# A change to a kernel

A Trainium2 kernel in raw Bass. Each change is traced through the code before it is run; then its result is given, and at the end why.

## The inputs

From the reference program:

~~~python
kernel_name = 'mk_macaron_d1_jaxref_r4_9f8d67'
~~~

The reference program's inputs, by name, type and shape:

~~~text
L0_attn_x: float32 [1, 4096, 256]
L0_attn_Wq: float32 [256, 256]
L0_attn_bq: float32 [256]
L0_attn_Wk: float32 [256, 256]
L0_attn_bk: float32 [256]
L0_attn_Wv: float32 [256, 256]
L0_attn_bv: float32 [256]
L0_attn_Wo: float32 [256, 256]
L0_attn_bo: float32 [256]
L0_ffn_router_weight: float32 [256, 8]
L0_ffn_gate_up_proj: float32 [8, 256, 512]
L0_ffn_gate_up_proj_bias: float32 [8, 512]
L0_ffn_down_proj: float32 [8, 256, 256]
L0_ffn_down_proj_bias: float32 [8, 256]
~~~

## The kernel

This version passes the check below. Parts that the changes do not touch are left out, as marked.

~~~python
from contextlib import ExitStack
import concourse.bass as bass
from concourse import mybir
ALU = mybir.AluOpType
ACT = mybir.ActivationFunctionType
AX = mybir.AxisListType
F32 = mybir.dt.float32
F32R = mybir.dt.float32r
BF16 = mybir.dt.bfloat16
I32 = mybir.dt.int32
U32 = mybir.dt.uint32
P = 128
T, H = 4096, 256
NT = T // P
NG = NT // 2
KC = H // P
E, I = 8, 256
# ... lines 18 to 22 left out
NS = T * TOPK // P + E
NP = NS // 2
FULL = T * TOPK // P + E - 1
RING = 4
# ... lines 27 to 32 left out
GLU_LIMIT = 6.9999536
MASKED = -3.0e38
SKIP = 16384.0
WEIGHTS_AT = {2: 0, 5: 1, 8: 2, 11: 3, 14: 4}
LOADS_AT = {5: 2, 8: 3, 11: 4, 14: 5}
C_ID, C_UP, C_BLK = 0, P, 2 * P
C_COS = 3 * P
C_SIN = C_COS + NT
C_P = C_SIN + NT * ROT
C_EPS = C_P + 2
C_E = C_EPS + 1
NCONST = C_E + E
NB = H
Q32, Q64 = 32, 64
# ... lines 47 to 52 stand in the diff
def repeat(eng, count, body):
    body(0)
    with eng.Fori(1, count) as it:
        body(it)
def stages(eng, step):
    for g in range(4):
        step(g, g, 0)
    with eng.Fori(1, NG // 4 - 1) as it:
        for j in range(4):
            step(it * 4 + j, j, it)
    for g in range(NG - 4, NG):
        step(g, g % 4, g // 4)
class Steps:
    def __init__(self, eng, sem, passed):
        self.eng, self.sem, self.passed, self.n, self.done_in_body = eng, sem, passed, 0, 0
    def hold(self):
        self.eng.sem_inc(self.passed, 1)
    def mark(self, ins):
        self.n = self.n + 1
        self.done_in_body += 1
        ins.then_inc(self.sem, 1)
        return self.n
    def need(self, n):
        self.eng.wait_ge(self.sem, n)
    def done(self, ins):
        self.need(self.mark(ins))
# ... lines 79 to 98 left out
def build(nc, x, Wq, bq, Wk, bk, Wv, bv, Wo, bo, Wr, Wup, bup, Wdn, bdn, consts, out):
# ... lines 100 to 102 left out
    def sem(name):
        return ctx.enter_context(nc.semaphore(name))
    def scratch(name, shape, dt=F32):
        return nc.dram_tensor(name, shape, dt).ap()
    with ctx:
# ... lines 108 to 119 left out
        xT = [sb(f"xT_{h}", [P, 2, 2, KC, P], F32R) for h in ("hi", "lo")]
# ... lines 121 to 131 left out
        slot_gate = sb("slot_gate", [P, RING, 2], F32)
# ... lines 133 to 140 left out
        ps = ctx.enter_context(nc.psum_tensor("ps", [P, 8, 512], F32))
        ident = cst[:, C_ID:C_ID + P]
        def area(at, *shape, dt=F32):
# ... lines 144 to 146 left out
            words = n // 2 if dt is BF16 else n
            assert at + words <= WORK
            v = work[:, at:at + words]
            if dt is not F32:
# ... lines 151 to 166 left out
        xg = area(0, RING, 2, H + 1)
# ... lines 168 to 170 left out
        ysb = area(4616, RING, 2, H)
# ... lines 172 to 189 left out
        pick = area(7104, NT)
        qin = area(3136, 4, 2, H)
        iint = area(6208, 256, dt=I32)
        bstage = area(2304, NB)
        x_loaded = [sem(f"x_loaded{c}") for c in range(4)]
        consts_loaded = sem("consts_loaded")
        router_loaded = sem("router_loaded")
        out_w_loaded = sem("out_w_loaded")
        raw_loaded = [sem(f"raw_loaded{b}") for b in range(2)]
        raw_hi = sem("raw_hi")
        raw_lo = sem("raw_lo")
        folded = sem("folded")
        up_hi = sem("up_hi")
        qk_loaded, qk_folded, qk_hi, qk_lo = sem("qk_loaded"), sem("qk_folded"), sem("qk_hi"), sem("qk_lo")
# ... lines 204 to 210 stand in the diff
        pool_step = sem("pool_step")
        pool_passed = sem("pool_passed")
        dve_passed = sem("dve_passed")
        class Norm:
            def __init__(self, n):
                s = self.s = lambda name: sem(f"{name}{n}")
                self.var, self.sd, self.norm_in, self.xn = s("var"), s("sd"), s("norm_in"), s("xn")
                self.x_T, self.x_hi, self.x_lo = s("x_T"), s("x_hi"), s("x_lo")
        class Layer(Norm):
            def __init__(self, n):
                super().__init__(n)
                s = self.s
                self.xn_stored = [s(f"xn_stored_{j}") for j in range(2 if n else 4)]
                self.xn_T, self.xn_Tsb = s("xn_T"), s("xn_Tsb")
# ... lines 225 to 229 left out
                self.hot_used, self.routed = s("hot_used"), s("routed")
                self.ones_in = s("ones_in")
                self.gathered = [s(f"gathered_{k}") for k in range(RING)]
                self.scattered = [s(f"scattered_{k}") for k in range(RING)]
                self.gu, self.glu, self.act = s("gu"), s("glu"), s("act")
                self.a_T, self.a_hi, self.a_lo = s("a_T"), s("a_hi"), s("a_lo")
                self.y_ps, self.y_sb = s("y_ps"), s("y_sb")
                self.y_loaded = [s(f"y_loaded_{j}") for j in range(4 if n else 2)]
                self.y_used = s("y_used")
        L = [Layer(0), Layer(1)]
        A = Norm(2)
        qk_ps, qk_sb, rot_parts, rot_done = sem("qk_ps"), sem("qk_sb"), sem("rot_parts"), sem("rot_done")
        xn_hi, xn_lo, rot_cos = sem("xn_hi"), sem("xn_lo"), sem("rot_cos")
        k_hi, k_lo, g_used = sem("k_hi"), sem("k_lo"), sem("g_used")
        q_stored = [sem("q_stored_a"), sem("q_stored_b")]
        q_loaded = [sem(f"q_loaded_{j}") for j in range(4)]
        mid_pe, mid_dve, m_hi, m_lo = sem("mid_pe"), sem("mid_dve"), sem("m_hi"), sem("m_lo")
        q_T, q_hi, q_lo, o_ps, x_done = sem("q_T"), sem("q_hi"), sem("q_lo"), sem("o_ps"), sem("x_done")
        out_stored = sem("out_stored")
        block = ctx.enter_context(nc.Block())
        x_v = x.rearrange("b (p i) h -> p (b i) h", p=P)
        out_v = out.rearrange("b (p i) h -> p (b i) h", p=P)
        xn_v = [d.rearrange("(p i) h -> p i h", p=P) for d in xn_dram]
# ... lines 253 to 258 stand in the diff
                    area(w, 2, QK, NS * 2, dt=BF16).rearrange("p v k (j r) -> p v k j r", r=2))
        @block.sync
        def _(sp):
            sp.dma_start(cst[:, :], consts).then_inc(consts_loaded, 16)
            def load_x(c):
                sp.dma_start(xs[:, 8 * c:8 * c + 8, :], x_v[:, 8 * c:8 * c + 8, :]).then_inc(x_loaded[c], 16)
            load_x(0)
            load_x(1)
            def load_raw(e, b):
                sp.dma_start(raw[:, b, 0:KC * F].rearrange("p (c f) -> p c f", c=KC),
                             Wup[bass.ds(e, 1)].rearrange("a (c p) f -> p (a c) f", p=P)).then_inc(raw_loaded[b], 16)
                sp.dma_start(first_row[:, b, :], Wup[bass.ds(e, 1), 0:1, :].rearrange("a r f -> (a r) f").to_broadcast(
                    [P, F])).then_inc(raw_loaded[b], 16)
                sp.dma_start(up_bias[:, b, :], bup[bass.ds(e, 1)]).then_inc(raw_loaded[b], 16)
                sp.dma_start(raw[:, b, KC * F:KC * (F + H)].rearrange("p (c f) -> p c f", c=KC),
                             Wdn[bass.ds(e, 1)].rearrange("a (c p) f -> p (a c) f", p=P)).then_inc(raw_loaded[b], 16)
            load_raw(0, 0)
            load_x(2)
            load_raw(1, 1)
            load_x(3)
            def load_folded(dst, w, w_bias, loaded):
                sp.dma_start(dst[:, 1, :], w[P:2 * P, :]).then_inc(loaded, 16)
                sp.dma_start(dst[1:P, 0, :], w[1:P, :]).then_inc(loaded, 16)
                sp.dma_start(dst[0:1, 0, :], w_bias.rearrange("(a o) -> a o", a=1)).then_inc(loaded, 16)
            for g in range(NG):
                sp.wait_ge(L[0].xn, g + 1)
                sp.dma_start(pair(xn_v[0], g)[:, :, 0:H - 1], xn_f[g % 4][:, :, 1:H]).then_inc(L[0].xn_stored[g % 4], 16)
                if g in LOADS_AT:
                    sp.wait_ge(raw_lo, LOADS_AT[g] - 1)
                    load_raw(LOADS_AT[g], LOADS_AT[g] % 2)
# ... lines 289 to 295 stand in the diff
            sp.dma_start(first_row[:, 1, 0:H], Wv[0:1, :].to_broadcast([P, H])).then_inc(qk_loaded, 16)
            def wait_scattered(n):
                for k in range(RING):
                    sp.wait_ge(L[n].scattered[k], 16 * sum(halves(s) for s in range(k, NP, RING)))
            wait_scattered(0)
            for b in range(2):
                sp.dma_start(ybuf[:, b], pair(y_v[0], b)).then_inc(L[0].y_loaded[b], 16)
            sp.wait_ge(qk_lo, 1)
            load_folded(wv, Wv, bv, out_w_loaded)
            sp.dma_start(wo, Wo.rearrange("(c p) o -> p c o", p=P)).then_inc(out_w_loaded, 16)
            with sp.Fori(0, NG // 2 - 1) as it:
                for b in range(2):
                    g = it * 2 + b
                    sp.wait_ge(L[0].y_used, g + 1)
                    sp.dma_start(ybuf[:, b], pair(y_v[0], g + 2)).then_inc(L[0].y_loaded[b], 16)
            for b in range(2):
                sp.wait_ge(q_stored[b], 16 * (NG // 2))
            sp.wait_ge(g_used, NG)
            for j in range(4):
                sp.dma_start(qin[:, j], pair(q_dram, j)).then_inc(q_loaded[j], 16)
            with sp.Fori(0, NG // 4 - 1) as it:
                for j in range(4):
                    g = it * 4 + j
                    sp.wait_ge(q_T, g + 1)
                    sp.dma_start(qin[:, j], pair(q_dram, g + 4)).then_inc(q_loaded[j], 16)
            wait_scattered(1)
            for j in range(4):
                sp.dma_start(ybuf[:, j], pair(y_v[1], j)).then_inc(L[1].y_loaded[j], 16)
            def finish(g, j, more):
                sp.wait_ge(L[1].y_used, g + 1)
                if more:
                    sp.dma_start(ybuf[:, j], pair(y_v[1], g + 4)).then_inc(L[1].y_loaded[j], 16)
                sp.dma_start(pair(out_v, g), pair(xs, g)).then_inc(out_stored, 16)
            with sp.Fori(0, NG // 4 - 1) as it:
                for j in range(4):
                    finish(it * 4 + j, j, True)
            for j in range(4):
                finish(NG - 4 + j, j, False)
            sp.wait_ge(out_stored, 16 * NG)
        @block.gpsimd
        def _(pool):
            st = Steps(pool, pool_step, pool_passed)
            pool.dma_start(wr[:, :, :], Wr.rearrange("(c p) e -> p c e", p=P)).then_inc(router_loaded, 16)
            numbers_v = numbers[:, :].rearrange("p (n k) -> p n k", k=2)
            def make_iotas():
                for k, (dst, n, pattern, base) in enumerate((
                        (iotaS, P, [[1, P], [0, 2]], 0),
                        (iotaJ, NS, [[1, NS], [0, 2]], 0),
# ... lines 344 to 350 stand in the diff
                for a in range(KC):
                    for f in range(0, dst.shape[-1], H):
                        ins = nc.gpsimd.tensor_tensor(dst[:, a, f:f + H], src[:, a, f:f + H],
                                                      hi[:, a, f:f + H].bitcast(F32), ALU.subtract)
                return ins
            for e in range(E):
                b = e % 2
                pool.wait_ge(up_hi, 2 * e + 2)
                low(up_w[1][:, :, e, :], raw[:, b, 0:KC * F].rearrange("p (c f) -> p c f", c=KC), up_w[0][:, :, e, :])
                pool.wait_ge(raw_hi, e + 1)
                low(dn_w[1][:, :, e, :], raw[:, b, KC * F:KC * (F + H)].rearrange("p (c f) -> p c f", c=KC),
                    dn_w[0][:, :, e, :]).then_inc(raw_lo, 1)
            def experts(n):
                l = L[n]
                for stored in l.xn_stored:
                    pool.wait_ge(stored, 16 * (NG // len(l.xn_stored)))
                pool.wait_ge(l.gates_stored, 16)
                pool.wait_ge(l.hot_used, NQC)
                nc.gpsimd.memset(xg[:, :, :, 0:1], 1.0).then_inc(l.ones_in, 1)
                pool.wait_ge(l.routed, 1)
                def gather(s):
                    k = s % RING
# ... lines 373 to 383 stand in the diff
                                                oob_is_err=False).then_inc(l.scattered[k], 16)
                for s in range(RING):
# ... lines 386 to 392 stand in the diff
                for s in range(NP - 2, NP):
                    scatter(s)
            experts(0)
            pool.wait_ge(qk_hi, 1)
            low(qk_w[1], qk_raw, qk_w[0]).then_inc(qk_lo, 1)
            def first_pass(g, j, it):
                b = j % 2
                last = isinstance(g, int) and g >= NG - 2
                if not last:
                    v = qk[:, b].rearrange("p u (h j c) -> p u h j c", j=HD // 2, c=2)
                    pool.wait_ge(rot_cos, g + 1)
                    pool.wait_ge(rot_parts, g + 1)
                    r, i = v[:, :, :, 0:ROT, 0], v[:, :, :, 0:ROT, 1]
                    nc.gpsimd.tensor_tensor(r, r, rotr, ALU.subtract)
                    nc.gpsimd.tensor_tensor(i, i, roti, ALU.add).then_inc(rot_done, 1)
                pool.wait_ge(xn_hi, g + 1)
                for u in range(2):
                    ins = nc.gpsimd.tensor_tensor(xn1[1][:, b, u, 0:H], xn_a[:, j, u],
                                                  xn1[0][:, b, u, 0:H].bitcast(F32), ALU.subtract)
                ins.then_inc(xn_lo, 1)
                if not last:
                    pool.wait_ge(k_hi, g + 1)
                    for u in range(2):
                        ins = nc.gpsimd.tensor_tensor(aT[1][:, u].rearrange("p c k -> p (c k)"), qk[:, b, u, H:2 * H],
                                                      aT[0][:, u].rearrange("p c k -> p (c k)").bitcast(F32), ALU.subtract)
# ... lines 418 to 426 left out
        def _(act):
            def bias_row(e, b):
# ... lines 429 to 431 left out
                nc.scalar.activation(into[:, :, 0], rows[:, :, 0], ACT.Copy)
                nc.scalar.activation(into[:, :, 1], rows[:, :, 1], ACT.Copy, bias=1.0).then_inc(bias_in, 1)
            def high_up(e, b, c):
                act.wait_ge(bias_in, e + 1)
                nc.scalar.activation(up_w[0][:, c, e, :], raw[:, b, c * F:(c + 1) * F], ACT.Copy).then_inc(up_hi, 1)
            def high_down(e, b):
                nc.scalar.activation(dn_w[0][:, :, e, :], raw[:, b, KC * F:KC * (F + H)].rearrange("p (c f) -> p c f", c=KC),
                                     ACT.Copy).then_inc(raw_hi, 1)
# ... lines 440 to 465 left out
            def xn_out(l, n, g, b):
                act.wait_ge(l.xn_T, g + 1)
                if n == 1:
                    act.dma_start(pair(xn_v[n], g)[:, :, 0:H - 1], xn_r[:, b, :, 1:H]).then_inc(l.xn_stored[b], 16)
                nc.scalar.activation(xTf[:, b], ps[:, b, :].rearrange("p (u c t) -> p u c t", u=2, c=KC),
                                     ACT.Copy).then_inc(l.xn_Tsb, 1)
            def logits_out(l, g, b):
                act.wait_ge(l.logits, g + 1)
                nc.scalar.activation(pair(logit, g), ps[:, 6 + b, 0:2 * E].rearrange("p (u e) -> p u e", u=2),
                                     ACT.Copy).then_inc(l.logit_sb, 1)
            def norm_step(l, n, g, b, first=False):
                if n == 1 and not (isinstance(g, int) and g == NG - 1):
                    sqrt_var(l, 1 - b, g + 1)
                xn_out(l, n, g, b)
                if not first:
# ... lines 481 to 487 stand in the diff
            for g in range(NG):
                if g % 4 == 1 and g + 3 < NG:
                    span_sqrt(g // 4 + 1)
                if g + 1 < NG:
                    k = (g + 1) % 4
                    wait(act, L[0].xn_stored[k], 16 * ((g + 1) // 4))
                    span_normalise(g + 1)
                norm_step(L[0], 0, g, g % 2, first=g == 0)
                if g in WEIGHTS_AT:
                    e = WEIGHTS_AT[g]
                    bias_row(e, e % 2)
                    for c in range(KC):
                        high_up(e, e % 2, c)
                if g - 1 in WEIGHTS_AT:
# ... lines 502 to 510 left out
            def gates(n):
# ... lines 512 to 518 left out
                    high_parts(6)
                for ch in range(NQC):
                    act.wait_ge(l.hot_tile, ch + 1)
                    if ch >= 2:
                        act.wait_ge(l.hot_used, ch - 1)
                    _, ht, values = hot(ch % 2)
                    nc.scalar.activation(values[:, 1], ht, ACT.Copy, scale=cst[:, C_P:C_P + 1]).then_inc(l.hot_hi, 1)
                    if ch == 1:
                        act.wait_ge(l.names_T, 1)
                        nc.scalar.activation(expert[:, :], ps[0:1, 5, 0:NS], ACT.Copy).then_inc(l.names, 1)
                    if n == 0 and ch == 2:
                        bias_row(7, 1)
                    if n == 0 and ch in (3, 4):
                        high_up(7, 1, ch - 3)
# ... lines 533 to 540 stand in the diff
                def a_hi(s, b):
                    act.wait_ge(l.a_T, s + 1)
                    wait(act, l.y_ps, s - 1)
                    n = halves(s)
                    nc.scalar.activation(aTb[b][0][:, 0:n],
                                         ps[:, 6, :].rearrange("p (u c t) -> p u c t", u=2, c=KC)[:, 0:n], ACT.Copy).then_inc(l.a_hi, 1)
                def half_glu(s, b, u):
                    if u == 0:
                        wait(act, l.act, s - 1)
                    act.wait_ge(l.gu, s * 2 + u + 1)
                    nc.scalar.activation(glu[:, b, u, :],
                                         ps[:, 2 + 2 * b + u, :].rearrange("p (f c) -> p f c", c=2)[:, :, 0],
                                         ACT.Gelu_apprx_sigmoid).then_inc(l.glu, 1)
# ... lines 554 to 564 stand in the diff
                        x_hi(s + 1, 1 - b)
                    half_glu(s, b, 0)
                    if halves(s) == 2:
                        half_glu(s, b, 1)
# ... lines 569 to 575 stand in the diff
                def body(it):
                    for d in range(RING):
                        step(it * RING + 1 + d, d, it)
                body(0)
# ... lines 580 to 590 stand in the diff
            nc.scalar.activation(qk_w[0][:, :, :], qk_raw, ACT.Copy).then_inc(qk_hi, 1)
            def xT_high(g, b):
                act.wait_ge(A.x_T, g + 1)
                nc.scalar.activation(xT[0][:, b], ps[:, b, :].rearrange("p (u c t) -> p u c t", u=2, c=KC),
                                     ACT.Copy).then_inc(A.x_hi, 1)
            def qk_out(g, b, k):
                wait(act, q_stored[b], 16 * k)
                wait(act, k_lo, g - 1)
                for u in range(2):
                    act.wait_ge(qk_ps, g * 2 + u + 1)
                    ins = nc.scalar.activation(qk[:, b, u, :], ps[:, 2 + 2 * b + u, :], ACT.Copy)
                ins.then_inc(qk_sb, 1)
            def xn_high(g, j):
                wait(act, g_used, g - 1)
                nc.scalar.activation(xn1[0][:, j % 2, :, 0:H], xn_a[:, j], ACT.Copy).then_inc(xn_hi, 1)
            def scale_cos(g, b):
                act.wait_ge(qk_sb, g + 1)
                for u in range(2):
                    w = qk[:, b, u, :].rearrange("p (h j c) -> p h j c", j=HD // 2, c=2)
                    ins = nc.scalar.activation(w[:, :, 0, :], w[:, :, 0, :], ACT.Copy,
# ... lines 611 to 614 left out
            def k_high(g, b):
                act.wait_ge(rot_done, g + 1)
                wait(act, g_used, g)
                nc.scalar.activation(aT[0].rearrange("p u c k -> p u (c k)"), qk[:, b, :, H:2 * H],
                                     ACT.Copy).then_inc(k_hi, 1)
            def first_pass(g, j, it):
                b, static = j % 2, isinstance(g, int)
                if not (static and g >= NG):
                    wait(act, xn_lo, g - 3)
# ... lines 624 to 640 left out
            def q_high(g, b):
                act.wait_ge(q_T, g + 1)
                nc.scalar.activation(xT[0][:, b], ps[:, 2 + b, :].rearrange("p (u c t) -> p u c t", u=2, c=KC),
                                     ACT.Copy).then_inc(q_hi, 1)
# ... lines 645 to 647 left out
            nc.scalar.activation(qk_w[0][:, :, 0:H], ps[:, 4, :].rearrange("p (a o) -> p a o", a=KC),
                                 ACT.Copy).then_inc(m_hi, 1)
            q_high(2, 0)
            sqrt_var(L[1], 0, 0)
            def second_pass(g, j, it):
                b = j % 2
                static = isinstance(g, int)
# ... lines 655 to 662 left out
        def _(pe):
            def transpose4(bank, src, n=2):
                for u in range(n):
                    for c in range(KC):
                        k = (u * KC + c) * P
                        ins = nc.tensor.transpose(ps[:, bank, k:k + P], src[:, u, c * P:(c + 1) * P], ident)
# ... lines 669 to 679 left out
            def xn_transpose(l, g, j):
                pe.wait_ge(l.xn, g + 1)
                transpose4(j % 2, xn_r[:, j % 2] if l is L[1] else xn_f[j]).then_inc(l.xn_T, 1)
# ... lines 683 to 689 left out
            def layer_norm_loop(l):
                xn_transpose(l, 0, 0)
                def step(g, j, it):
                    if not (isinstance(g, int) and g == NG - 1):
# ... lines 694 to 696 left out
            def route(l):
# ... lines 698 to 703 left out
                for c in range(NQC):
# ... lines 705 to 713 left out
                    if c == 0:
                        pe.wait_ge(l.name_col, 1)
                        nc.tensor.matmul(ps[0:1, 5, 0:P], name_col[:, 0:1], ident, start=True,
                                         stop=True).then_inc(l.names_T, 1)
            def keep_running(count):
                for _ in range(count):
                    nc.tensor.transpose(ps[:, 4, 0:P], ident, ident)
            names = [[pe.alloc_register(f"expert_{k}{u}") for u in range(2)] for k in range(RING)]
            def experts(l):
                keep_running(50)
                pe.wait_ge(l.routed, 1)
                pe.wait_ge(raw_lo, E)
                pe.wait_ge(raw_hi, E)
                pe.wait_ge(l.ones_in, 1)
                def load_names(s, k):
                    pe.load(names[k], expert[0:1, bass.ds(s * 2, 2)])
# ... lines 730 to 740 stand in the diff
                                      up_w[1][:, c, bass.ds(e, 1), :], c == KC - 1, start=c == 0)
                    ins.then_inc(l.gu, 1)
                def a_transpose(s, b):
                    pe.wait_ge(l.act, s + 1)
                    wait(pe, l.a_lo, s)
# ... lines 746 to 754 stand in the diff
                                          dn_w[0][:, c, bass.ds(e[u], 1), :], dn_w[1][:, c, bass.ds(e[u], 1), :],
                                          c == KC - 1)
                    ins.then_inc(l.y_ps, 1)
                def step(s, d, it):
                    b, last = (1 + d) % 2, isinstance(s, int) and s + 1 >= NP
                    if not last:
                        x_transpose(s + 1, 1 - b, (d + 2) % RING, it + (d + 2) // RING)
                    e = named((d + 1) % RING)
                    up(s, b, 0, e[0])
                    if not last:
                        load_names(s + 1, (d + 2) % RING)
                    if halves(s) == 2:
                        up(s, b, 1, e[1])
                    a_transpose(s - 1, 1 - b)
                    if not (isinstance(s, int) and s < 2):
# ... lines 770 to 777 stand in the diff
                up(0, 0, 1, e[1])
                pe.wait_ge(bias_split, 1)
                def body(it):
# ... lines 781 to 791 stand in the diff
            def a_in(g, j):
                pe.wait_ge(A.xn, g + 1)
                transpose4(j % 2, xn_a[:, j]).then_inc(A.x_T, 1)
            def project(g, b):
                for u in range(2):
                    o = ps[:, 2 + 2 * b + u, :]
                    if u == 0:
                        pe.wait_ge(A.x_lo, g + 1)
                    for c in range(KC):
                        ins = product(o, xT[0][:, b, u, c, :], xT[1][:, b, u, c, :], qk_w[0][:, c, :], qk_w[1][:, c, :],
                                      c == KC - 1, start=c == 0)
                    ins.then_inc(qk_ps, 1)
            def key_sums(g, b, first=False, last=False):
                pe.wait_ge(xn_lo, g + 1)
# ... lines 806 to 815 left out
            def first_pass(g, j, it):
                static = isinstance(g, int)
# ... lines 818 to 821 left out
                if static and g == 0:
                    keep_running(12)
                if not (static and g < 3):
                    key_sums(g - 3, (j + 1) % 2, first=static and g == 3, last=static and g == NG + 2)
            keep_running(80)
# ... lines 827 to 847 left out
            def attend(g, b):
                for u in range(2):
                    o = ps[:, 4 + b, u * H:(u + 1) * H]
                    if u == 0:
                        wait(pe, x_done, g - 1)
# ... lines 853 to 855 left out
                    for a in range(KC):
                        ins = product(o, xT[0][:, b, u, a, :], xT[1][:, b, u, a, :], qk_w[0][:, a, 0:H],
# ... lines 858 to 864 left out
            def second_pass(g, j, it):
                b, static = j % 2, isinstance(g, int)
# ... lines 867 to 878 left out
        def _(dve):
# ... lines 880 to 886 left out
            def make_select():
                st.done(v.tensor_tensor(rows, ident[:, 0:E + 1], ident[:, Q32:Q32 + E + 1], ALU.add))
                st.done(v.tensor_tensor(rows, rows, ident[:, Q64:Q64 + E + 1], ALU.add))
                st.done(v.tensor_copy(select[:, :, :], rows[:, :, None].to_broadcast([P, E + 1, P])))
                st.done(v.tensor_scalar(not_first, cst[:, C_P:C_P + 1], 1.0, -1.0, ALU.min, ALU.mult))
            def split_biases():
                dve.wait_ge(bias_loaded, 16 * 6)
                st.done(v.tensor_copy(biases[:, :], bstage))
                st.done(v.tensor_tensor(bstage, bstage, biases[:, :], ALU.subtract))
                for q in (Q32, Q64):
                    st.done(v.tensor_copy(biases[q:q + 32, :], bstage[q:q + 32]))
                st.done(v.tensor_tensor(bstage[Q64:Q64 + 32], bstage[Q64:Q64 + 32], biases[Q64:Q64 + 32, :], ALU.subtract))
                v.tensor_copy(biases[Q64:Q64 + 32, :], bstage[Q64:Q64 + 32]).then_inc(bias_split, 1)
            def fold(e, b, k):
                dve.wait_ge(raw_loaded[b], 64 * (k + 1))
                w = raw[:, b, 0:KC * F].rearrange("p (c f) -> p c f", c=KC)
                v.tensor_tensor(w, w, first_row[:, b, None, :].to_broadcast([P, KC, F]), ALU.subtract).then_inc(folded, 1)
            def fold_rows(w, row):
                v.tensor_tensor(w[:, 1, :], w[:, 1, :], row, ALU.subtract)
# ... lines 906 to 919 left out
            def inverse(l, g, b):
                dve.wait_ge(l.sd, g + 1)
                return st.mark(v.reciprocal(small[:, 12 + 2 * b:14 + 2 * b], small[:, 8 + 2 * b:10 + 2 * b]))
            def normalise(l, dst, g, b, inverted):
                st.need(inverted)
                for u in range(2):
                    ins = v.tensor_scalar(dst[:, u, 0:H], xs[:, bass.ds(g * 2 + u, 1), :].rearrange("p a h -> p (a h)"),
                                          mv[b][u][:, 0:1], small[:, 12 + 2 * b + u:13 + 2 * b + u],
                                          ALU.subtract, ALU.mult)
                ins.then_inc(l.xn, 1)
            def scale_and_shift(l, g, b):
                wait(dve, l.xn, g - 1)
# ... lines 932 to 975 left out
            def span_shifts(c):
                dve.wait_ge(L[0].sd, c + 1)
                wait(dve, L[0].xn, 4 * (c - 1))
# ... lines 979 to 998 left out
            def route(n):
# ... lines 1000 to 1013 left out
                v.tensor_tensor(small[:, 16:16 + NT], top[:, 1, :], top[:, 0, :], ALU.subtract).then_inc(l.gap, 1)
# ... lines 1015 to 1056 left out
                st.done(v.tensor_copy(nam[:, 1, :], ps[:, 3, 0:NS]))
                st.done(v.scalar_tensor_tensor(out=nam[:, 1, :], in0=ps[:, 3, NS:2 * NS], scalar=float(NQ // 2),
                                               in1=nam[:, 1, :], op0=ALU.mult, op1=ALU.add))
                st.done(v.tensor_scalar(nam[:, 0, :], nam[:, 1, :], 0.0, SKIP, ALU.is_equal, ALU.mult))
                v.scalar_tensor_tensor(out=sidx[:, :], in0=nam[:, 1, :], scalar=-1.0, in1=nam[:, 0, :],
                                       op0=ALU.add, op1=ALU.add)
                st.done(v.tensor_scalar(gidx[:, :], nam[:, 1, :], -1.0, 0.0, ALU.add, ALU.max))
                st.done(v.tensor_single_scalar(gidx[:, :], gidx[:, :], 1, ALU.logical_shift_right))
                dve.wait_ge(l.names, 1)
                v.engine_nop().then_inc(l.routed, 1)
                st.done(v.tensor_single_scalar(parity[:, :], sidx[:, :], 1, ALU.bitwise_and))
                st.done(v.tensor_copy(second[:, :], parity[:, :]))
                st.done(v.tensor_scalar(sign[:, :], second[:, :], -1.0, 0.5, ALU.mult, ALU.add))
                st.done(v.tensor_scalar(second[:, :], second[:, :], 0.5, None, ALU.mult))
# ... lines 1071 to 1083 stand in the diff
                def a_lo(s, b):
                    dve.wait_ge(l.a_hi, s + 1)
                    n = halves(s)
                    v.tensor_tensor(aTb[b][1][:, 0:n],
                                    ps[:, 6, :].rearrange("p (u c t) -> p u c t", u=2, c=KC)[:, 0:n],
                                    aTb[b][0][:, 0:n].bitcast(F32), ALU.subtract).then_inc(l.a_lo, 1)
                def clip(s, b, u):
                    if u == 0:
                        wait(dve, l.act, s)
                    dve.wait_ge(l.glu, s * 2 + u + 1)
                    return v.tensor_scalar(upv[:, u, :],
                                           ps[:, 2 + 2 * b + u, :].rearrange("p (f c) -> p f c", c=2)[:, :, 1],
                                           1.0 - LIMIT, 1.0 + LIMIT, ALU.max, ALU.min)
                def activate(s, b, between=None):
                    n = halves(s)
                    ins = clip(s, b, 0)
                    if between is not None:
                        between()
                    if n == 2:
                        ins = clip(s, b, 1)
# ... lines 1104 to 1111 stand in the diff
                        x_lo(s + 1, 1 - b, (d + 2) % RING)
                    activate(s, b)
                    a_lo(s - 1, 1 - b)
                def body(it):
                    for d in range(RING):
                        step(it * RING + 1 + d, d)
                st.loop((NP - 1) // RING, RING, body)
# ... lines 1119 to 1126 stand in the diff
                def add(c):
                    return v.tensor_tensor(pair(xs, g), pair(xs, g), ybuf[:, j, :, c, :], ALU.add)
                first = st.mark(add(0))
                if between is not None:
                    between()
                st.need(first)
                add(1).then_inc(l.y_used, 1)
            route(0)
            experts(L[0])
            def xT_low(g, b):
                dve.wait_ge(A.x_hi, g + 1)
                v.tensor_tensor(xT[1][:, b], ps[:, b, :].rearrange("p (u c t) -> p u c t", u=2, c=KC),
                                xT[0][:, b].bitcast(F32), ALU.subtract).then_inc(A.x_lo, 1)
            def rotate(g, b):
                dve.wait_ge(qk_sb, g + 1)
                wait(dve, rot_done, g)
# ... lines 1143 to 1147 left out
            def rotate_whole(g, b):
# ... lines 1149 to 1158 left out
                v.tensor_tensor(r, r, rotr, ALU.subtract)
                v.tensor_tensor(i, i, roti, ALU.add).then_inc(rot_done, 1)
            def key_low(g, b):
                dve.wait_ge(k_hi, g + 1)
                v.tensor_tensor(aT[1].rearrange("p u c k -> p u (c k)"), qk[:, b, :, H:2 * H],
                                aT[0].rearrange("p u c k -> p u (c k)").bitcast(F32), ALU.subtract).then_inc(k_lo, 1)
            def first_pass(g, j, it):
                b, static = j % 2, isinstance(g, int)
# ... lines 1167 to 1188 left out
            def q_low(g, b):
                dve.wait_ge(q_hi, g + 1)
                v.tensor_tensor(xT[1][:, b], ps[:, 2 + b, :].rearrange("p (u c t) -> p u c t", u=2, c=KC),
                                xT[0][:, b].bitcast(F32), ALU.subtract).then_inc(q_lo, 1)
# ... lines 1193 to 1200 left out
            v.tensor_tensor(qk_w[1][:, :, 0:H], ps[:, 4, :].rearrange("p (a o) -> p a o", a=KC),
                            qk_w[0][:, :, 0:H].bitcast(F32), ALU.subtract).then_inc(m_lo, 1)
# ... lines 1203 to 1209 left out
            def second_pass(g, j, it):
                b, static = j % 2, isinstance(g, int)
# ... lines 1212 to 1215 left out
                wait(dve, l1.xn_stored[b], 16 * k)
# ... lines 1217 to 1266 left out
~~~

## The check

Each version is built for the chip and then run in the instruction-level simulator with its race detector on. The run must end, and the outputs must be finite and agree with the reference within bounds. A version can fail by a data race, a semaphore race, a deadlock, NaN or inf, wrong values, a read of memory that it has not written, or a refusal by the build. The simulator fills memory that was never written with NaN and refuses most reads of bytes that still belong to an earlier tile.

## Change 1, to the kernel above

~~~diff
--- before.py
+++ after.py
@@ -47,6 +47,10 @@
 WORK = 8192
 def halves(s):
     return min(2, FULL - 2 * s) if isinstance(s, int) else 2
+def turned(s):
+    return s + 2
+def evicted(s, u):
+    return s + 1 if isinstance(s, int) and s < NP - 3 else NP - 3 + 2 * (s - NP + 3) + u + 1
 def wait(eng, sem, n):
     if not (isinstance(n, int) and n <= 0):
         eng.wait_ge(sem, n)
@@ -204,7 +208,7 @@
         bias_in = sem("bias_in")
         bias_loaded = sem("bias_loaded")
         bias_split = sem("bias_split")
-        bias_zeroed = sem("bias_zeroed")
+        first_tile_in = sem("first_tile_in")
         consts_made = sem("consts_made")
         iotas_made = sem("iotas_made")
         dve_step = sem("dve_step")
@@ -253,6 +257,8 @@
         y_v = [d.rearrange("(p i k) h -> p i k h", p=P, k=TOPK) for d in y_dram]
         def pair(v, g):
             return v[:, bass.ds(g * 2, 2)]
+        def y_bank(s):
+            return {NP - 3: 0, NP - 1: 1}.get(s, 7) if isinstance(s, int) else 7
         def hot(b):
             h, j, w = ((0, 512, 800), (6208, 6720, 1376))[b]
             return (area(h, QK, P, 2, dt=BF16), area(j, QK, NS, 2, dt=BF16),
@@ -289,7 +295,7 @@
             for e in (6, 7):
                 sp.wait_ge(raw_lo, e - 1)
                 load_raw(e, e % 2)
-            sp.wait_ge(L[0].routed, 1)
+            sp.wait_ge(L[0].x_T, turned(RING))
             for w, w_bias, c in ((Wq, bq, 0), (Wk, bk, H)):
                 load_folded(qk_raw[:, :, c:c + H], w, w_bias, qk_loaded)
                 sp.dma_start(first_row[:, 0, c:c + H], w[0:1, :].to_broadcast([P, H])).then_inc(qk_loaded, 16)
@@ -344,7 +350,7 @@
                         (numbers_v, NQ // 2, [[2, NQ // 2], [1, 2]], 1))):
                     st.done(nc.gpsimd.iota(iint[:, 0:n * 2], pattern=pattern, base=base, channel_multiplier=0))
                     st.done(nc.gpsimd.tensor_copy(dst[:, :, :], iint[:, 0:n * 2].rearrange("p (a b) -> p a b", b=2)))
-            nc.gpsimd.memset(bstage, 0.0).then_inc(bias_zeroed, 1)
+            st.mark(nc.gpsimd.memset(bstage, 0.0))
             make_iotas()
             pool.sem_inc(iotas_made, 1)
             def low(dst, src, hi):
@@ -373,11 +379,11 @@
                     for u in range(halves(s)):
                         pool.indirect_dma_start(xg[:, k, u, 1:H + 1], None, xn_dram[n],
                                                 bass.IndirectOffsetOnAxis(ap=gidx[:, 2 * s + u:2 * s + u + 1], axis=0)
-                                                ).then_inc(l.gathered[k], 16)
+                                                ).then_inc(first_tile_in if s == 0 and u == 0 else l.gathered[k], 16)
                 def scatter(s):
                     k = s % RING
-                    pool.wait_ge(l.y_sb, s + 1)
                     for u in range(halves(s)):
+                        pool.wait_ge(l.y_sb, evicted(s, u))
                         pool.indirect_dma_start(y_dram[n],
                                                 bass.IndirectOffsetOnAxis(ap=sidx[:, 2 * s + u:2 * s + u + 1], axis=0),
                                                 ysb[:, k, u, :], None, bounds_check=T * TOPK - 1,
@@ -386,7 +392,7 @@
                     gather(s)
                 for s in range(NP):
                     if s + RING < NP:
-                        pool.wait_ge(l.x_lo, s + 1)
+                        pool.wait_ge(l.x_lo, turned(s))
                         gather(s + RING)
                     if s >= 2:
                         scatter(s - 2)
@@ -481,7 +487,7 @@
                     logits_out(l, g - 1, 1 - b)
             span_sqrt(0)
             span_normalise(0)
-            act.wait_ge(bias_zeroed, 1)
+            act.wait_ge(pool_step, 1)
             for q in (0, Q32, Q64):
                 act.dma_start(bstage[q:q + E, :], bdn).then_inc(bias_loaded, 16)
                 act.dma_start(bstage[q + E:q + E + 1, :], bo.rearrange("(a o) -> a o", a=1)).then_inc(bias_loaded, 16)
@@ -533,8 +539,13 @@
                     if n == 0 and ch == 5:
                         high_down(7, 1)
             def experts(l):
+                def x_hi_tile(b, u):
+                    act.wait_ge(l.x_T, u + 1)
+                    nc.scalar.activation(xT[0][:, b, u],
+                                         ps[:, b, :].rearrange("p (u c t) -> p u c t", u=2, c=KC)[:, u],
+                                         ACT.Copy).then_inc(l.x_hi, 1)
                 def x_hi(s, b):
-                    act.wait_ge(l.x_T, s + 1)
+                    act.wait_ge(l.x_T, turned(s))
                     n = halves(s)
                     nc.scalar.activation(xT[0][:, b, 0:n],
                                          ps[:, b, :].rearrange("p (u c t) -> p u c t", u=2, c=KC)[:, 0:n], ACT.Copy).then_inc(l.x_hi, 1)
@@ -554,11 +565,13 @@
                 def y_out(s, k, rounds):
                     act.wait_ge(l.y_ps, s + 1)
                     wait(act, l.scattered[k], 32 * rounds)
-                    act.wait_ge(l.x_lo, s + 1)
+                    act.wait_ge(l.act, s + 1)
+                    late = isinstance(s, int) and s >= NP - 3
                     for u in range(halves(s)):
-                        ins = nc.scalar.activation(ysb[:, k, u, :], ps[:, 7, u * H:(u + 1) * H], ACT.Copy,
+                        ins = nc.scalar.activation(ysb[:, k, u, :], ps[:, y_bank(s), u * H:(u + 1) * H], ACT.Copy,
                                                    scale=slot_gate[:, k, u:u + 1])
-                    ins.then_inc(l.y_sb, 1)
+                        if late or u == 1:
+                            ins.then_inc(l.y_sb, 1)
                 def step(s, d, it):
                     b = (1 + d) % 2
                     if not (isinstance(s, int) and s + 1 >= NP):
@@ -569,7 +582,8 @@
                     a_hi(s - 1, 1 - b)
                     if not (isinstance(s, int) and s < 2):
                         y_out(s - 2, (d + 3) % RING, it - (d == 0))
-                x_hi(0, 0)
+                x_hi_tile(0, 0)
+                x_hi_tile(0, 1)
                 half_glu(0, 0, 0)
                 x_hi(1, 1)
                 half_glu(0, 0, 1)
@@ -580,11 +594,21 @@
                 body(1)
                 with act.Fori(2, (NP - 1) // RING) as it:
                     body(it)
-                for s in range((NP - 1) // RING * RING + 1, NP):
+                for s in range((NP - 1) // RING * RING + 1, NP - 2):
                     step(s, (s - 1) % RING, (s - 1) // RING)
-                y_out(NP - 2, (NP - 2) % RING, (NP - 2) // RING)
+                def y_last(s):
+                    y_out(s, s % RING, s // RING)
+                x_hi(NP - 1, 1)
+                half_glu(NP - 2, 0, 0)
+                a_hi(NP - 3, 1)
+                y_last(NP - 4)
+                half_glu(NP - 2, 0, 1)
+                y_last(NP - 3)
+                a_hi(NP - 2, 0)
+                half_glu(NP - 1, 1, 0)
+                y_last(NP - 2)
                 a_hi(NP - 1, 1)
-                y_out(NP - 1, (NP - 1) % RING, (NP - 1) // RING)
+                y_last(NP - 1)
             gates(0)
             experts(L[0])
             act.wait_ge(qk_folded, 1)
@@ -730,11 +754,22 @@
                 def named(k):
                     return [pe.snap(r, min_val=0, max_val=E - 1) for r in names[k]]
                 def x_transpose(s, b, k, rounds):
-                    pe.wait_ge(l.gathered[k], 32 * rounds + 16 * halves(s))
+                    pe.wait_ge(l.gathered[k], 32 * rounds + 16 * (1 if k == 0 else halves(s)))
                     transpose4(b, xg[:, k], halves(s)).then_inc(l.x_T, 1)
+                def x_transpose_tile(u):
+                    if u == 0:
+                        pe.wait_ge(first_tile_in, 16 * (2 if l is L[1] else 1))
+                    else:
+                        pe.wait_ge(l.gathered[0], 16)
+                    for c in range(KC):
+                        k = (u * KC + c) * P
+                        ins = nc.tensor.transpose(ps[:, 0, k:k + P], xg[:, 0, u, c * P:(c + 1) * P], ident)
+                    ins.then_inc(l.x_T, 1)
                 def up(s, b, u, e):
-                    if u == 0:
-                        pe.wait_ge(l.x_lo, s + 1)
+                    if isinstance(s, int) and s == 0:
+                        pe.wait_ge(l.x_lo, u + 1)
+                    elif u == 0:
+                        pe.wait_ge(l.x_lo, turned(s))
                     o = ps[:, 2 + 2 * b + u, :]
                     for c in range(KC):
                         ins = product(o, xT[0][:, b, u, c, :], xT[1][:, b, u, c, :], up_w[0][:, c, bass.ds(e, 1), :],
@@ -746,9 +781,10 @@
                     transpose4(6, act_v[:, b], halves(s)).then_inc(l.a_T, 1)
                 def down(s, b, e):
                     pe.wait_ge(l.a_lo, s + 1)
-                    wait(pe, l.y_sb, s)
+                    if y_bank(s) == 7:
+                        wait(pe, l.y_sb, min(s, NP - 3) if isinstance(s, int) else s)
                     for u in range(halves(s)):
-                        o = ps[:, 7, u * H:(u + 1) * H]
+                        o = ps[:, y_bank(s), u * H:(u + 1) * H]
                         bias(o, e[u])
                         for c in range(KC):
                             ins = product(o, aTb[b][0][:, u, c, :], aTb[b][1][:, u, c, :],
@@ -770,8 +806,9 @@
                         down(s - 2, b, named((d + 3) % RING))
                 load_names(0, 0)
                 load_names(1, 1)
-                x_transpose(0, 0, 0, 0)
-                keep_running(12)
+                x_transpose_tile(0)
+                keep_running(6)
+                x_transpose_tile(1)
                 e = named(0)
                 up(0, 0, 0, e[0])
                 x_transpose(1, 1, 1, 0)
@@ -781,11 +818,23 @@
                     for d in range(RING):
                         step(it * RING + 1 + d, d, it)
                 repeat(pe, (NP - 1) // RING, body)
-                for s in range((NP - 1) // RING * RING + 1, NP):
+                for s in range((NP - 1) // RING * RING + 1, NP - 2):
                     step(s, (s - 1) % RING, (s - 1) // RING)
-                down(NP - 2, 0, named((NP - 2) % RING))
+                def down_last(s):
+                    down(s, s % 2, named(s % RING))
+                x_transpose(NP - 1, 1, (NP - 1) % RING, (NP - 1) // RING)
+                e = named((NP - 2) % RING)
+                up(NP - 2, 0, 0, e[0])
+                load_names(NP - 1, (NP - 1) % RING)
+                a_transpose(NP - 3, 1)
+                down_last(NP - 4)
+                up(NP - 2, 0, 1, e[1])
+                down_last(NP - 3)
+                a_transpose(NP - 2, 0)
+                up(NP - 1, 1, 0, named((NP - 1) % RING)[0])
+                down_last(NP - 2)
                 a_transpose(NP - 1, 1)
-                down(NP - 1, 1, named((NP - 1) % RING))
+                down_last(NP - 1)
             layer_norm_loop(L[0])
             route(L[0])
             experts(L[0])
@@ -1071,13 +1120,20 @@
                 if n == 0:
                     split_biases()
             def experts(l):
-                def x_lo(s, b, k):
-                    dve.wait_ge(l.x_hi, s + 1)
-                    n = halves(s)
-                    for u in range(n):
+                def gates_in(s, k):
+                    for u in range(halves(s)):
                         v.scalar_tensor_tensor(out=slot_gate[:, k, u:u + 1], in0=xg[:, k, u, H:H + 1],
                                                scalar=sign[:, bass.ds(s * 2 + u, 1)],
                                                in1=second[:, bass.ds(s * 2 + u, 1)], op0=ALU.mult, op1=ALU.add)
+                def x_lo_tile(b, u):
+                    dve.wait_ge(l.x_hi, u + 1)
+                    v.tensor_tensor(xT[1][:, b, u], ps[:, b, :].rearrange("p (u c t) -> p u c t", u=2, c=KC)[:, u],
+                                    xT[0][:, b, u].bitcast(F32), ALU.subtract).then_inc(l.x_lo, 1)
+                def x_lo(s, b, k):
+                    dve.wait_ge(l.x_hi, turned(s))
+                    n = halves(s)
+                    if not (isinstance(s, int) and s == 1):
+                        gates_in(s, k)
                     v.tensor_tensor(xT[1][:, b, 0:n],
                                     ps[:, b, :].rearrange("p (u c t) -> p u c t", u=2, c=KC)[:, 0:n],
                                     xT[0][:, b, 0:n].bitcast(F32), ALU.subtract).then_inc(l.x_lo, 1)
@@ -1104,8 +1160,11 @@
                     st.done(ins)
                     v.scalar_tensor_tensor(out=act_v[:, b, 0:n], in0=glu[:, b, 0:n], scalar=GLU_LIMIT,
                                            in1=upv[:, 0:n, :], op0=ALU.min, op1=ALU.mult).then_inc(l.act, 1)
-                x_lo(0, 0, 0)
+                x_lo_tile(0, 0)
+                x_lo_tile(0, 1)
+                gates_in(0, 0)
                 activate(0, 0, lambda: x_lo(1, 1, 1))
+                gates_in(1, 1)
                 def step(s, d):
                     b = (1 + d) % 2
                     if not (isinstance(s, int) and s + 1 >= NP):
@@ -1119,8 +1178,12 @@
                 if l is L[0]:
                     dve.wait_ge(qk_loaded, 16 * 9)
                     fold_rows(qk_raw, first_row[:, 0, :]).then_inc(qk_folded, 1)
-                for s in range((NP - 1) // RING * RING + 1, NP):
+                for s in range((NP - 1) // RING * RING + 1, NP - 2):
                     step(s, (s - 1) % RING)
+                x_lo(NP - 1, 1, (NP - 1) % RING)
+                activate(NP - 2, 0, lambda: a_lo(NP - 3, 1))
+                a_lo(NP - 2, 0)
+                activate(NP - 1, 1)
                 a_lo(NP - 1, 1)
             def combine(l, g, j, k, between=None):
                 dve.wait_ge(l.y_loaded[j], 16 * (k + 1))
~~~

### Trace

1. Hunks in order.
 - Helpers: `turned(s)=s+2`, and `evicted(s,u)` for the y_sb counts.
 - `bias_zeroed` is replaced by `first_tile_in`.
 - `y_bank`: PSUM bank 0 for s=NP-3, 1 for NP-1, otherwise 7.
 - SP: the qk_raw loads now wait on `L[0].x_T` instead of `routed`.
 - Pool: the bstage memset becomes `st.mark` on `pool_step`; gather(0) u=0 increments `first_tile_in`; scatter waits per half; the gather refill waits on `x_lo >= turned(s)`.
 - ACT: waits on `pool_step` 1; `x_hi_tile` on PSUM bank 0; y_out waits on `act`, reads `y_bank` and increments per half late; the tail is unrolled.
 - PE: `x_transpose_tile` on bank 0; new counts in `x_transpose`, `up` and `down`; a new tail.
 - DVE: `gates_in` is split from `x_lo`; `x_lo_tile` on bank 0; a new tail.

2. Constants. The two adds over `c` in combine give TOPK=2, so NS=64+8=72, NP=36, FULL=71. `halves(35)`=min(2,1)=1 and all others are 2. The loops cover s=1..32; after the change only s=33 uses `step`, and 34 and 35 are written out.

3. x_T, x_hi and x_lo counts. Tile 0 gives 1, tile 1 gives 2, s=1 gives 3, s=35 gives 37. `turned(35)`=37. `up` for s=0 waits on u+1, others on s+2. Counts agree on PE, ACT and DVE.

4. gathered[0] and first_tile_in. Does moving one increment break slot 0? gather(0) leaves 16 on gathered[0]; s=4 adds 32, giving 48. `32 * rounds + 16 * (1 if k == 0 ...)` with rounds=1 is 48. Slot 3 at s=35: 32*8+16=272, the true total. first_tile_in reaches 16 in layer 0 and 32 in layer 1, matching `16 * (2 if l is L[1] else 1)`. This closes.

5. SP wait. `turned(RING)`=6 is met by x_transpose(4), which PE reaches only after `pe.wait_ge(l.routed, 1)` and `raw_lo, E`. It is stronger than the old wait. DVE's `qk_loaded` wait comes after its loop, while x_T 6 arrives during the loop, so there is no cycle. The count remains 2*(3+1)+1=9.

6. bstage. Is the memset the first pool_step increment? `make_iotas` is only defined above it and called below; the memset is the first `st` operation printed. pool_step 1 therefore means bstage is zeroed: the next mark comes from an iota, whose order after the memset is the Pool queue's. No fault is visible here.

7. y_sb and the tail. s=0..32 gives 33, then 33 gives 34 and 35, 34 gives 36 and 37, 35 gives 38. `evicted(32,u)`=33, `evicted(33,·)`=34/35, `evicted(34,·)`=36/37, `evicted(35,0)`=33+4+1=38. down(34) on bank 7 waits for min(34,33)=33, so y_out(32) has drained bank 7. Bank 0 for down(33): PE has already waited for x_lo 36 in up(34), so x_lo(34) has finished with bank 0. Bank 1 for down(35): up(35) waited for x_lo 37. These close.

8. Tail deadlock? PE runs up(34,0), a_transpose(33), down(32), up(34,1), down(33). ACT runs x_hi(35), half_glu(34,0), a_hi(33), y(32), half_glu(34,1). DVE runs x_lo(35), clip 0, a_lo(33), clip 1. a_hi(33) needs a_T 34 from a_transpose(33), which needs act 34 from s=33; a_lo(33) follows a_hi(33); down(33) follows a_lo(33). Each wait points backwards. No cycle.

9. First tiles on bank 0. PE:
`x_transpose_tile(0)`, `keep_running(6)`, `x_transpose_tile(1)`.
Tile 0 ends with x_T=1; tile 1 writes `ps[:, 0, 256:512]` after only `pe.wait_ge(l.gathered[0], 16)`. ACT's `x_hi_tile(0, 0)` waits for x_T 1 and reads `ps[:, 0]` columns 0..255. Is tile 1's PE write held until that read ends? PE waits on neither x_hi nor x_lo before it. DVE's `x_lo_tile(0, 0)` also reads bank 0 after x_hi 1, again unordered against PE, and unordered against ACT's `x_hi_tile(0, 1)`.

10. Do disjoint columns save this? Each bank is 2 KiB per partition, 512 fp32 words; both tiles are in bank 0 on all 128 partitions. The Trainium skill's page "PSUM — Partial Sum Buffer" states that two different engines on one bank and quadrant at once raise `PSUM_COLLISION` even at disjoint columns, reads against reads included. The six `keep_running` transposes into bank 4 are only a delay: when gathered[0] arrives later than tile 0, tile 1 can meet the read. The suspicion stands.

11. gates_in against the gather refill. DVE runs `x_lo_tile(0, 0)`, `x_lo_tile(0, 1)`, then `gates_in(0, 0)`, which reads `xg[:, 0, u, H:H + 1]`. Pool at s=0 waits for `l.x_lo, turned(0)`=2, met by x_lo_tile(0,1), then issues gather(4), which writes `xg[:, 0, u, 1:H + 1]`, column H included. Previously the gate reads preceded the increment; now they follow it. Does anything else hold gather(4)? The body of `gather` contains only k and the DMA loop, so nothing does.

12. Slot 1 is wider open. `x_lo(1,1,1)` skips the gates because of `s == 1` and increments x_lo to 3. Pool then passes `turned(1)`=3 and issues gather(5) into xg[:,1]. `gates_in(1, 1)` comes only after `activate(0, 0, ...)` has gone through clip 1, which waits for glu 2. scatter(0), with its y_sb wait, comes after gather(5) in Pool order, so it does not help. If the DMA lands first, slot_gate for pair 1 takes pair 5's gates.

13. Later pairs: for s≥2 `gates_in` precedes the incrementing subtraction inside `x_lo`, so the refill is covered. slot_gate: `act` s+1 follows gates_in(s) on DVE for s=0 and 1 too, so y_out's new wait covers its read. Slot reuse: x_hi(s+1) comes after y_out(s-3) on ACT, which covers the overwrite.

14. Ranking. Two orderings are missing, both in the first expert pairs of layer 0: PE against ACT and DVE on PSUM bank 0 (steps 9 and 10), met first, and Pool's gather against the DVE gate read in xg slots 0 and 1 (steps 11 and 12), which holds on every schedule because no semaphore path exists. Counts, the tail and the new banks close. Wrong gates might follow, but a race detector should report the unordered accesses earlier. The forecast is a data race.

Verdict before the run: it fails with a data race (chance of passing: 6 in 100).

### Result

The version failed with a data race.

~~~text
PsumBankConflict: PSUM bank conflict (core 0): Activation READ(ps) and the earlier PE WRITE(ps) both use PSUM bank 0, partitions 0-31, and nothing orders them: the earlier instruction is PE instruction #256 and engine Activation is only synchronized with PE instructions through #248.
Prior Instruction I-3419 :  PE Matmult out=[dt.float32@ps_set+384:[[4096, 128], [1, 128]]] in=[dt.float32@cst_set:[[587, 128], [1, 128]], dt.float32@work_set+385:[[8192, 128], [1, 128]]] start_tensor_calc=True stop_tensor_calc=True is_transpose=True tile_size=(128, 128) tile_position=(0, 0)  update:S[x_T0]++1
Current Instruction I-1880 : ACT Activation wait:S[x_T0]>=1 out=[dt.float32r@xT_hi_set:[[1024, 128], [1, 256]]] in=[dt.float32@ps_set:[[4096, 128], [1, 256]], 0, 1, 0] func=ActivationFunctionType.Copy  update:S[x_hi0]++1
~~~

## Trying a fix

Step 9 found this: I-3419 is tile 1's `c=1` transpose (`ps_set+384`, PE #256), I-1880 is `x_hi_tile(0, 0)`, whose `x_T0>=1` reaches only #248, tile 0's last transpose. Tile 1 needs another bank, free until `a_transpose(0)`: bank 6. Steps 11 and 12's refills must wait for `act`.

~~~diff
--- before.py
+++ after.py
@@ -393,5 +393,5 @@
                 for s in range(NP):
                     if s + RING < NP:
-                        pool.wait_ge(l.x_lo, turned(s))
+                        pool.wait_ge(l.act if s < 2 else l.x_lo, s + 1 if s < 2 else turned(s))
                         gather(s + RING)
                     if s >= 2:
@@ -543,5 +543,5 @@
                     act.wait_ge(l.x_T, u + 1)
                     nc.scalar.activation(xT[0][:, b, u],
-                                         ps[:, b, :].rearrange("p (u c t) -> p u c t", u=2, c=KC)[:, u],
+                                         ps[:, 6 * u, :].rearrange("p (u c t) -> p u c t", u=2, c=KC)[:, u],
                                          ACT.Copy).then_inc(l.x_hi, 1)
                 def x_hi(s, b):
@@ -764,5 +764,5 @@
                     for c in range(KC):
                         k = (u * KC + c) * P
-                        ins = nc.tensor.transpose(ps[:, 0, k:k + P], xg[:, 0, u, c * P:(c + 1) * P], ident)
+                        ins = nc.tensor.transpose(ps[:, 6 * u, k:k + P], xg[:, 0, u, c * P:(c + 1) * P], ident)
                     ins.then_inc(l.x_T, 1)
                 def up(s, b, u, e):
@@ -1128,5 +1128,5 @@
                 def x_lo_tile(b, u):
                     dve.wait_ge(l.x_hi, u + 1)
-                    v.tensor_tensor(xT[1][:, b, u], ps[:, b, :].rearrange("p (u c t) -> p u c t", u=2, c=KC)[:, u],
+                    v.tensor_tensor(xT[1][:, b, u], ps[:, 6 * u, :].rearrange("p (u c t) -> p u c t", u=2, c=KC)[:, u],
                                     xT[0][:, b, u].bitcast(F32), ALU.subtract).then_inc(l.x_lo, 1)
                 def x_lo(s, b, k):
~~~

Tile 1 now has bank 6 to itself on PE, ACT and DVE; `a_transpose(0)` reuses it only after `act` 1, behind both reads. `gather(4)` waits for `act` 1 and `gather(5)` for `act` 2, each behind its gate reads; both counts need only pairs already gathered, so no cycle appears. The main risk is left-out routing code that still uses bank 6, though `routed` likely orders it. A second hidden fault in the tail is less likely. A pass is expected. Chance of passing: 77 in 100.

The patched version passed the check.

The pass confirms bank 6 for tile 1, with both readers moved too; the patched version was not run on a chip. That cures the conflict. No run tested the Pool hunk alone. It gives up the early refill of slots 0 and 1: `gather(5)` waits for `act` 2, though `gates_in(1, 1)` comes before pair 1's clips. "must wait for `act`" is too strong: the gate reads could precede the `x_lo` increments.

## Why change 1 failed

The deciding rule, in the message and on the Trainium skill's PSUM page, is per bank and quadrant, so disjoint columns do not help. The old kernel finished both tiles with one `transpose4` before `x_T` rose.

A chip would be harmed whenever the accesses overlap: that page gives `PSUM_COLLISION`, status 1004 and wrong data in colliding reads.

The trace in hindsight. The forecast was right. Steps 9 and 10 decided it. The recount agrees: NP is 36, `x_T` 37 for the last pair, `y_sb` 38, slot 3 at 272.

The second fault, in steps 11 and 12, was not run to a report. The patched version does not have it: `gather(4)` and `gather(5)` wait for `act` 1 and 2, which rise after `gates_in(0, 0)` and `gates_in(1, 1)`. Step 14 places both gaps in layer 0, but they lie in `experts(l)`, written for either layer.

To carry over. When one producer step is split in two and the consumer starts after the first half, check that the second half's write either touches another PSUM bank or quadrant than that consumer's read, or is ordered against it. Check also that every read of the input buffer still precedes the increment that releases it.
